# A change to a kernel

A Trainium2 kernel in raw Bass. Each change is traced through the code before it is run; then its result is given, and at the end why.

## The inputs

The reference program's inputs, by name, type and shape:

~~~text
x: float32 [32, 64, 512]
ctx_4096: float32 [32, 64, 512]
g_xattn: float32 [2]
g_ffn: float32 [2]
L0_xattn_Wq: float32 [64, 64]
L0_xattn_bq: float32 [64]
L0_xattn_Wk: float32 [64, 64]
L0_xattn_bk: float32 [64]
L0_xattn_Wv: float32 [64, 64]
L0_xattn_bv: float32 [64]
L0_xattn_Wo: float32 [64, 64]
L0_xattn_bo: float32 [64]
L0_ffn_gate_w: float32 [16, 512]
L0_ffn_w_gate_up: float32 [16, 256, 512]
L0_ffn_w_down: float32 [16, 512, 128]
L0_ffn_shared_w_gate_up: float32 [1024, 512]
L0_ffn_shared_w_down: float32 [512, 512]
L1_xattn_Wq: float32 [64, 64]
L1_xattn_bq: float32 [64]
L1_xattn_Wk: float32 [64, 64]
L1_xattn_bk: float32 [64]
L1_xattn_Wv: float32 [64, 64]
L1_xattn_bv: float32 [64]
L1_xattn_Wo: float32 [64, 64]
L1_xattn_bo: float32 [64]
L1_ffn_qweight: int32 [8, 512, 16]
L1_ffn_lut4: float32 [512, 16]
L1_ffn_lut8: float32 [512, 256]
L1_ffn_bias: float32 [512]
~~~

## The kernel

This version passes the check below. Parts that the changes do not touch are left out, as marked.

~~~python
from contextlib import ExitStack
import concourse.bass as bass
from concourse import mybir
P = 128
B, C, T = 32, 64, 512
TILES = B * C // P
TC = T // P
HEADS0, WINDOW = 8, 16
HD = C // HEADS0
GROUPS = 2 * HEADS0
LEFT = WINDOW // 2
PADDED = T + WINDOW - 1
HEADS1 = 8
LH = T // HEADS1
EXPERTS, EI, SI = 16, 128, 512
SLOT_TILES = 2 * B * C // P + EXPERTS - 1
SLOTS = SLOT_TILES * P
UNROLL = 4
TURNS = (SLOT_TILES + UNROLL - 1) // UNROLL
LAST_TILES = SLOT_TILES - UNROLL * (TURNS - 1)
OF_BUFFER = (SLOT_TILES + 1) // 2, SLOT_TILES // 2
PICK_TURN = 2
WL_BANKS = 0, 1, 6, 7
CODES = 16
EPS = 1e-5
WORK = 10750
ALU = mybir.AluOpType
ACT = mybir.ActivationFunctionType
AX = mybir.AxisListType
F32, F16, I32, U32 = mybir.dt.float32, mybir.dt.float16, mybir.dt.int32, mybir.dt.uint32
CT = 64
CHUNKS = T // CT
STEPS, ROUNDS = 8, 4
QK_STEPS = ((0, 0, 2, 0), (0, 2, 2, 2), (1, 0, 2, 4), (1, 2, 2, 6), (2, 0, 4, 8), (0, 0, 4, 12))
QK_OF_GROUP = 2, 4, 5, 6
SBANK, RBANK, PB_BANKS = 4, 6, 6
AV_SLOTS = (1, 0), (1, 1), (2, 0), (2, 1), (0, 0), (0, 1), (1, 0), (1, 1)
GW = 4
SLOT = GW * T
PAIRED = 6
A_LINKS = 3
R_LINKS = 4
LATE_EXPERTS = 4
def later(i, first=1):
    return not (isinstance(i, int) and i < first)
def follows(i, n):
    return not (isinstance(i, int) and i + n >= TILES)
def build(nc, a):
    ctx = ExitStack()
    with ctx:
        def sb(name, shape, dt=F32):
            return ctx.enter_context(nc.sbuf_tensor(name, shape, dt))
        def sem(name):
            return ctx.enter_context(nc.semaphore(name))
        X = sb("X", [P, TILES, T])
        w_att = sb("w_att", [P, 8, P])
        bias_att = sb("bias_att", [P, 8])
        ident = sb("ident", [P, P])
        gates = sb("gates", [P, 4])
# ... lines 60 to 66 left out
        ctx_t = sb("ctx_t", [P, T])
        xn = sb("xn", [P, T])
        xo = sb("xo", [P, T])
        counts = xo[:, 0:(TILES + 1) * EXPERTS].rearrange("p (i e) -> p i e", e=EXPERTS)
# ... lines 71 to 78 left out
        ps = ctx.enter_context(nc.psum_tensor("ps", [P, 8, 512], F32))
        used = {}
        def carve(area, key, n):
            at = used.get(key, 0)
            used[key] = at + n
            assert used[key] <= area.shape[1], (key, used[key])
            return area[:, at:at + n]
# ... lines 86 to 92 left out
        k_pad = w1(PADDED + 1)
# ... lines 94 to 113 left out
        zr = [w1l(SLOT) for _ in range(3)]
# ... lines 115 to 153 left out
        picked = w2s(4 * T).rearrange("p (o i) -> p o i", o=4)
        to_tile = [t[:, 0:TILES * SLOT_TILES // 2].bitcast(F16).rearrange("p (c s) -> p c s", s=SLOT_TILES) for t in (xn, ctx_t)]
        bits = picked.rearrange("p o i -> p (o i)").bitcast(I32).rearrange("p (b m n) -> p b m n", b=4, n=8)
        w3 = lambda n: carve(w_exp.rearrange("p e n -> p (e n)"), 3, n)
# ... lines 158 to 168 left out
        xfT = w3(T)
        obuf = w3(T)
        m3 = w3(8)
        s3 = w3(8)
        r3 = w3(8)
        bqk = w3(2 * P).rearrange("p (a o) -> p a o", a=2)
        bias_ffn = w3(T)
        x2_rows = nc.dram_tensor("x2_rows", [B * C, T], F32, kind="Internal").ap()
        y_slots = nc.dram_tensor("y_slots", [SLOTS, T], F32, kind="Internal").ap()
        y_rows = y_slots.rearrange("(r s) d -> r s d", s=SLOT_TILES)
        x_rows = a["x"].rearrange("b c t -> (b c) t")
        c_rows = a["ctx"].rearrange("b c t -> (b c) t")
        o_rows = a["out"].rearrange("b c t -> (b c) t")
        S = {}
        for name in """zeroed small_loaded layer1_loaded shared_loaded iota_done ident_done gates_done gbias_done x_loaded ctx_loaded
                experts_loaded stats_ready veps_ready rstd_ready a_normed b_normed normed
                late_loaded
                heads_done heads_turned spread_ready q_projected k_projected v_projected q_copied k_copied v_copied
                qk_done d_done diff_read exp_done p_ready bc_done av_read pairs_added w_done r_read xo2_ready x1_done
                x1_ready a_link x2_stored x2_turned x2T_ready logits_done logits_read r_link routed gated g_done u_done
                tanh_done act_ready act_turned actT_ready down_done xffn_ready ffn_added
                c_link tri_ready counted ranked slots_ready e1_done to_row_ready d_to_tile_ready p_to_tile_ready
                ids_summed ids_ready tables_loaded
                experts_known picked_ready added
                y_col wl_turned wlT_ready const3_loaded gated_bias bias_added q3_done k3_done xn_ready
                qk3_ready v_done v3_copied prT_ready halves_ready half_mixed top_ready s3_done d_link d3_ready e3_done p3_ready pT_done av_done
                xh_ready wo3_done xo3_ready xo3_added xf_turned xfT_ready y3_done out_ready out_stored""".split():
            S[name] = sem(name)
        for u in range(UNROLL):
            S[f"gathered{u}"] = sem(f"gathered{u}")
        for b in range(2):
            for name in "turned xT_ready gu_done th2_done act2_ready act2_turned act2T_ready dn_done ysb_ready y_stored".split():
                S[f"{name}{b}"] = sem(f"{name}{b}")
        for u in range(4):
            for k in range(2):
                S[f"rows{u}{k}_gathered"] = sem(f"rows{u}{k}_gathered")
        s = type("Sems", (), S)
        def S_(name):
            return S[name]
        def windows(t, start, n, step, width):
            return bass.AP(t.tensor, t.offset + start, [list(t.ap[0]), [step, n], [1, width]])
        def chunk_windows(t, start):
            return bass.AP(t.tensor, t.offset + start, [list(t.ap[0]), [CT, 4], [1, GW], [1, CT]])
        def spread_bank(m, c):
            return (2 + 4 * m + c) % PB_BANKS
        def half_slot(n):
            slot, h = AV_SLOTS[n]
            return zr[slot][:, h * (SLOT // 2):(h + 1) * (SLOT // 2)]
        def token_of(h):
            return token[:, h * 8:(h + 1) * 8].unsqueeze(2).unsqueeze(3).broadcast_to([P, TILES // 2, 2, SLOT_TILES])
        N_FIRST = 2 + 2 + 1
        N_LAYER1 = 2
        block = ctx.enter_context(nc.Block())
        @block.sync
        def _(sp):
            def load(dst, src, sm=s.small_loaded):
                sp.dma_start(dst, src).then_inc(sm, 16)
# ... lines 226 to 231 left out
            def load_x(i):
                sp.wait_ge(s.x_loaded, 16 * i)
                sp.dma_start(X[:, bass.ds(i, 1), :], x_rows[bass.ds(i * P, P), :]).then_inc(s.x_loaded, 16)
            def load_ctx(i):
                sp.wait_ge(s.v_projected, i)
                sp.dma_start(ctx_t[:, :], c_rows[bass.ds(i * P, P), :]).then_inc(s.ctx_loaded, 16)
            def load_expert(e, done=s.experts_loaded):
                sp.dma_start(w_exp[:, bass.ds(e, 1), 0:TC * 2 * EI], a["w_gu"][bass.ds(e * P, P), :]).then_inc(done, 16)
                sp.dma_start(w_exp[:, bass.ds(e, 1), TC * 2 * EI:], a["w_dn"][bass.ds(e * P, P), :]).then_inc(done, 16)
            def store_x2(i):
                sp.wait_ge(s.b_normed, i + 1)
                sp.dma_start(x2_rows[bass.ds(i * P, P), :], x2).then_inc(s.x2_stored, 16)
            def turn(i, before=True, expert=True):
                if follows(i, 1):
                    load_ctx(i + 1)
                if expert:
                    load_expert(i)
                if follows(i, 2):
                    load_x(i + 2)
                if before:
                    store_x2(i - 1)
# ... lines 253 to 267 left out
            store_x2(last)
            sp.wait_ge(s.w_done, STEPS * TILES)
            load(lut, a["lut4"], s.tables_loaded)
            load(words, a["words"], s.tables_loaded)
# ... lines 272 to 275 left out
            def store_y(it, u):
                b = u % 2
                sp.wait_ge(S_(f"ysb_ready{b}"), 2 * it + u // 2 + 1)
                sp.dma_start(y_rows[:, bass.ds(UNROLL * it + u, 1), :], ysb[b]).then_inc(S_(f"y_stored{b}"), 16)
# ... lines 280 to 290 left out
            def out_tile(i):
                sp.wait_ge(s.out_ready, i + 1)
                sp.dma_start(o_rows[bass.ds(i * P, P), :], obuf).then_inc(s.out_stored, 16)
            def next_ctx(i):
                sp.wait_ge(s.v_done, i)
                sp.dma_start(ctx_t[:, :], c_rows[bass.ds(i * P, P), :]).then_inc(s.ctx_loaded, 16)
# ... lines 297 to 308 left out
        def _(pool):
            pool.memset(w_att[:, :, :], 0.0).then_inc(s.zeroed, 1)
            pool.memset(consts[:, 0:1], -0.5).then_inc(s.iota_done, 1)
            pool.memset(k_pad, 0.0).then_inc(s.iota_done, 1)
            pool.memset(v_pad, 0.0).then_inc(s.iota_done, 1)
            pool.iota(iota16, pattern=[[1, EXPERTS]], base=0, channel_multiplier=0,
# ... lines 315 to 331 left out
            def root():
                pool.wait_ge(s.stats_ready, 1)
                pool.sem_clear(s.stats_ready)
                pool.tensor_scalar(veps[:, :], mv[:, 1:2], EPS, None, ALU.add).then_inc(s.veps_ready, 1)
                pool.wait_ge(s.veps_ready, 1)
                pool.sem_clear(s.veps_ready)
                pool.tensor_tensor(rstd[:, :], veps[:, :], consts[:, 0:1], ALU.pow).then_inc(s.rstd_ready, 1)
            def add_pairs():
                for n in range(PAIRED):
                    z = half_slot(n)
                    pool.wait_ge(s.av_read, n + 1)
                    pool.tensor_tensor(z[:, 0:SLOT // 4], z[:, 0:SLOT // 4], z[:, SLOT // 4:SLOT // 2],
                                       ALU.add).then_inc(s.pairs_added, 1)
            def add_ffn(i):
                pool.wait_ge(s.xffn_ready, i + 1)
                pool.tensor_tensor(X[:, bass.ds(i, 1), :], X[:, bass.ds(i, 1), :], xffn.unsqueeze(1),
                                   ALU.add).then_inc(s.ffn_added, 1)
            def count(i):
                pool.wait_ge(s.routed, i + 1)
                pool.wait_ge(s.counted, 2 * i + 1)
                pool.tensor_tensor(counts[:, bass.ds(i + 1, 1), :], counts[:, bass.ds(i, 1), :],
                                   onehot[:, bass.ds(i, 1), 0, :], ALU.add).then_inc(s.counted, 1)
                pool.wait_ge(s.r_link, R_LINKS * (i + 1))
                pool.wait_ge(s.counted, 2 * i + 2)
                pool.tensor_tensor(counts[:, bass.ds(i + 1, 1), :], counts[:, bass.ds(i + 1, 1), :],
                                   onehot[:, bass.ds(i, 1), 1, :], ALU.add).then_inc(s.counted, 1)
            def turn(i, before2=True, before=True, after=True):
                if before:
                    root()
                if after:
                    root()
                add_pairs()
                if before2:
                    add_ffn(i - 2)
                if before:
                    count(i - 1)
            root()
            turn(0, before2=False, before=False)
            turn(1, before2=False)
            with pool.Fori(2, TILES - 1) as i:
                turn(i)
            turn(TILES - 1, after=False)
            pool.wait_ge(s.w_done, STEPS * TILES)
            pool.memset(ones, 1.0).then_inc(s.tri_ready, 1)
            pool.memset(tri, 1.0).then_inc(s.tri_ready, 1)
            pool.iota(token, pattern=[[P, TILES]], base=0, channel_multiplier=1,
                      allow_small_or_imprecise_dtypes=True).then_inc(s.tri_ready, 1)
            pool.iota(slot_no, pattern=[[1, SLOT_TILES]], base=0, channel_multiplier=0,
                      allow_small_or_imprecise_dtypes=True).then_inc(s.tri_ready, 1)
            pool.iota(row_no, pattern=[[1, P]], base=0, channel_multiplier=0,
                      allow_small_or_imprecise_dtypes=True).then_inc(s.tri_ready, 1)
            pool.iota(codes, pattern=[[1, CODES]], base=0, channel_multiplier=0,
                      allow_small_or_imprecise_dtypes=True).then_inc(s.tri_ready, 1)
            pool.memset(low_bits.bitcast(mybir.dt.uint8), 1).then_inc(s.tri_ready, 1)
            pool.wait_ge(s.tri_ready, 7)
# ... lines 387 to 389 left out
            root()
            add_ffn(TILES - 2)
            pool.wait_ge(s.p_to_tile_ready, 1)
            pool.tensor_tensor(to_tile[1].rearrange("p (i k) s -> p i k s", k=2), to_tile[1].rearrange("p (i k) s -> p i k s", k=2),
                               token_of(1), ALU.mult).then_inc(s.p_to_tile_ready, 1)
            pool.wait_ge(s.ids_ready, 1)
            pool.wait_ge(s.x2_stored, 16 * TILES)
            pool.wait_ge(s.u_done, TILES)
            def gather_slots(t):
                n, u = divmod(t, UNROLL)
                if n:
                    pool.wait_ge(S_(f"gathered{u}"), 16 * n)
                    pool.wait_ge(S_(f"turned{u % 2}"), 2 * (n - 1) + u // 2 + 1)
                pool.indirect_dma_start(out=xg[u], out_offset=None, in_=x2_rows,
                                        in_offset=bass.IndirectOffsetOnAxis(ap=ids[:, t:t + 1], axis=0)
                                        ).then_inc(S_(f"gathered{u}"), 16)
# ... lines 406 to 413 left out
            def gather(i):
                n, u = divmod(i, 4)
                for k in range(2):
                    if n:
                        pool.wait_ge(S_(f"rows{u}{k}_gathered"), 16 * n)
                    pool.indirect_dma_start(out=yg[:, i, k, :], out_offset=None, in_=y_slots,
                                            in_offset=bass.IndirectOffsetOnAxis(ap=slot_of[:, i, k:k + 1], axis=0)
                                            ).then_inc(S_(f"rows{u}{k}_gathered"), 16)
            def add_bias(i):
                pool.wait_ge(s.normed, i + 1)
                pool.tensor_tensor(X[:, bass.ds(i, 1), :], X[:, bass.ds(i, 1), :], bias_ffn.unsqueeze(1),
                                   ALU.add).then_inc(s.bias_added, 1)
            def turn3(i):
                if follows(i, 2):
# ... lines 428 to 439 left out
            pool.wait_ge(s.gated_bias, 1)
            for i in range(TILES):
                turn3(i)
            root()
            add_bias(TILES - 1)
        @block.scalar
        def _(act_e):
            sc = act_e
            sc.dma_start(gates[:, 0:4], a["gate4"].partition_broadcast(P)).then_inc(s.small_loaded, 16)
            for h in range(2):
                sc.dma_start(bias_att[h * C:(h + 1) * C, :], a["b_att"]).then_inc(s.small_loaded, 16)
            sc.wait_ge(s.small_loaded, 16 * N_FIRST)
            sc.activation(gates[:, :], gates[:, :], ACT.Tanh).then_inc(s.gates_done, 1)
            def turned(i):
                sc.wait_ge(s.x2_turned, i + 1)
                sc.activation(x2T, ps[:, 2, :], ACT.Copy).then_inc(s.x2T_ready, 1)
            def copy_q(i):
                sc.wait_ge(s.q_projected, i + 1)
                sc.activation(q, ps[:, RBANK, :], ACT.Identity, bias=bias_att[:, 0:1]).then_inc(s.q_copied, 1)
            def copy_k(i):
                sc.wait_ge(s.k_projected, i + 1)
                if later(i):
                    sc.wait_ge(s.d_done, 4 * i)
                sc.activation(k_pad[:, LEFT:LEFT + T], ps[:, RBANK + 1, :], ACT.Identity, bias=bias_att[:, 1:2]).then_inc(s.k_copied, 1)
            def copy_v(i):
                sc.wait_ge(s.v_projected, i + 1)
                if later(i):
                    sc.wait_ge(s.w_done, STEPS * i)
                sc.activation(v_pad[:, LEFT:LEFT + T], ps[:, 3, :], ACT.Identity, bias=bias_att[:, 2:3]).then_inc(s.v_copied, 1)
            def gate_swapped(i):
                sc.wait_ge(s.w_done, STEPS * (i + 1))
                if later(i):
                    sc.wait_ge(s.x1_done, i)
                for h in range(2):
                    rows, other = slice(h * C, (h + 1) * C), slice((1 - h) * C, (2 - h) * C)
                    sc.activation(xo2[other], ps[rows, RBANK + 1, :], ACT.Identity, bias=gbias[rows, 0:1],
                                  scale=gates[rows, 0:1]).then_inc(s.xo2_ready, 1)
            def gate(i):
                sc.wait_ge(s.g_done, i + 1)
                if later(i):
                    sc.wait_ge(s.act_ready, i)
                sc.activation(th, ps[:, 0, :], ACT.Tanh, scale=0.5).then_inc(s.tanh_done, 1)
            def exps(i):
                sc.wait_ge(s.diff_read, i + 1)
                sc.activation(ps[:, SBANK:SBANK + 2, :], ps[:, SBANK:SBANK + 2, :], ACT.Exp, scale=HD ** -0.5).then_inc(s.exp_done, 1)
            def gate_ffn(i):
                sc.wait_ge(s.down_done, i + 1)
                if later(i):
                    sc.wait_ge(s.ffn_added, i)
                sc.activation(xffn, ps[:, 0, :], ACT.Copy, scale=gates[:, 2:3]).then_inc(s.xffn_ready, 1)
            def turn(i, before2=True, before=True, after=True):
                if before:
                    gate_swapped(i - 1)
                copy_v(i)
                if before2:
                    gate_ffn(i - 2)
                if before:
                    turned(i - 1)
                exps(i)
                if before:
                    gate(i - 1)
                if after:
                    copy_k(i + 1)
                    copy_q(i + 1)
# ... lines 504 to 522 left out
            def copy_xT(it, u):
                b, k = u % 2, 2 * it + u // 2
                sc.wait_ge(S_(f"turned{b}"), k + 1)
                sc.activation(xT[b], ps[:, b, :], ACT.Copy).then_inc(S_(f"xT_ready{b}"), 1)
            def copy_act2(it, u):
                b, k = u % 2, 2 * it + u // 2
                sc.wait_ge(S_(f"act2_turned{b}"), k + 1)
                sc.activation(act2T[b], ps[:, 2 + b, 0:EI], ACT.Copy).then_inc(S_(f"act2T_ready{b}"), 1)
            def copy_y(it, u):
                b, k = u % 2, 2 * it + u // 2
                sc.wait_ge(S_(f"dn_done{b}"), k + 1)
                if later(it) or u >= 2:
                    sc.wait_ge(S_(f"y_stored{b}"), 16 * k)
                sc.activation(ysb[b], ps[:, 4 + u, :], ACT.Copy).then_inc(S_(f"ysb_ready{b}"), 1)
# ... lines 537 to 557 left out
            def copy_v(i):
                sc.wait_ge(s.v_done, i + 1)
                sc.activation(vv[0], ps[:, 4, :], ACT.Identity, bias=bias_att[:, 6:7]).then_inc(s.v3_copied, 1)
                for h in range(2):
                    rows, other = slice(h * C, (h + 1) * C), slice((1 - h) * C, (2 - h) * C)
                    sc.activation(vv[1][other], ps[rows, 4, :], ACT.Identity,
                                  bias=bias_att[rows, 6:7]).then_inc(s.v3_copied, 1)
            def copy_xf(i):
                sc.wait_ge(s.xf_turned, i + 1)
                sc.activation(xfT, ps[:, 5, :], ACT.Copy).then_inc(s.xfT_ready, 1)
# ... lines 568 to 597 left out
        def _(dve):
            def part_statistics(src):
                dve.bn_stats(stats[:, :], src).then_inc(s.halves_ready, 1)
            def aggregate():
                dve.wait_ge(s.halves_ready, 1)
                dve.sem_clear(s.halves_ready)
                dve.bn_aggr(mv[:, :], stats[:, :]).then_inc(s.stats_ready, 1)
            def statistics(src):
                part_statistics(src)
                aggregate()
            def root_in():
                dve.wait_ge(s.rstd_ready, 1)
                dve.sem_clear(s.rstd_ready)
            def normalise(src, out, done):
                dve.tensor_scalar(out, src, mv[:, 0:1], rstd[:, :], ALU.subtract, ALU.mult).then_inc(done, 1)
            def row_tile(i):
                return X[:, bass.ds(i, 1), :].squeeze(1)
            sv = ps[:, SBANK:SBANK + 2, :].rearrange("p b (w t) -> p (b w) t", t=CT)
            dv = diff.rearrange("p (w t) -> p w t", t=CT)
            def per_window(t):
                return t.unsqueeze(1).broadcast_to([P, WINDOW, CT])
            def qk(i, n):
                slot, at, nw, w = QK_STEPS[n]
                if n == 0:
                    dve.wait_ge(s.q_copied, i + 1)
                    dve.wait_ge(s.k_copied, i + 1)
                if n == 0 and later(i):
                    dve.wait_ge(s.w_done, STEPS * i - 2)
                if n == 2 and later(i):
                    dve.wait_ge(s.w_done, STEPS * i)
                if n == 5:
                    dve.wait_ge(s.d_done, 4 * i + 1)
                dve.tensor_tensor(zr[slot][:, at * T:(at + nw) * T].rearrange("p (w t) -> p w t", w=nw),
                                  q.unsqueeze(1).broadcast_to([P, nw, T]), windows(k_pad, w, nw, 1, T),
                                  ALU.mult).then_inc(s.qk_done, 1)
            def scores_max(i):
                dve.wait_ge(s.d_done, 4 * (i + 1))
                dve.tensor_reduce(smax, sv.rearrange("p w t -> p t w"), AX.X, ALU.max).then_inc(s.a_link, 1)
                dve.wait_ge(s.a_link, A_LINKS * i + 1)
                dve.tensor_tensor(sv, sv, per_window(smax), ALU.subtract).then_inc(s.diff_read, 1)
            def sum_exps(i):
                dve.wait_ge(s.exp_done, i + 1)
                dve.tensor_reduce(ssum, sv.rearrange("p w t -> p t w"), AX.X, ALU.add).then_inc(s.a_link, 1)
            def invert_sums(i):
                dve.wait_ge(s.a_link, A_LINKS * i + 2)
                dve.reciprocal(srec, ssum).then_inc(s.a_link, 1)
            def normalise_exps(i):
                dve.wait_ge(s.a_link, A_LINKS * (i + 1))
                dve.tensor_tensor(dv, sv, per_window(srec), ALU.mult).then_inc(s.p_ready, 1)
            def av(i, n):
                m, par = divmod(n, 2)
                if n == 0:
                    dve.wait_ge(s.v_copied, i + 1)
                if n >= 6:
                    dve.wait_ge(s.w_done, STEPS * i + n - 5)
                bank = spread_bank(m, 2 * par)
                dve.wait_ge(s.bc_done, ROUNDS * i + m + 1)
                dve.tensor_tensor(half_slot(n).rearrange("p (w c t) -> p c w t", w=GW, c=4),
                                  ps[:, bank:bank + 2, :].rearrange("p b (h w t) -> p (b h) w t", h=2, w=GW),
                                  chunk_windows(v_pad, 4 * CT * par + GW * m), ALU.mult).then_inc(s.av_read, 1)
            def residual(i):
                dve.wait_ge(s.w_done, STEPS * (i + 1))
                dve.scalar_tensor_tensor(X[:, bass.ds(i, 1), :], ps[:, RBANK:RBANK + 1, :], gates[:, 0:1], X[:, bass.ds(i, 1), :],
                                         ALU.mult, ALU.add).then_inc(s.r_read, 1)
                dve.wait_ge(s.r_read, i + 1)
                dve.wait_ge(s.xo2_ready, 2 * (i + 1))
                dve.tensor_tensor(X[:, bass.ds(i, 1), :], X[:, bass.ds(i, 1), :], xo2.unsqueeze(1),
                                  ALU.add).then_inc(s.x1_ready, 1)
                dve.wait_ge(s.x1_ready, 1)
                dve.sem_clear(s.x1_ready)
                statistics(row_tile(i))
            def finish_residual(i):
                root_in()
                dve.sem_inc(s.x1_done, 1)
                if later(i):
                    dve.wait_ge(s.x2_stored, 16 * i)
                    dve.wait_ge(s.x2_turned, i)
                normalise(row_tile(i), x2, s.b_normed)
            def start(i):
                dve.wait_ge(s.x_loaded, 16 * (i + 1))
                dve.tensor_copy(held[:, :], consts[:, 0:1])
                part_statistics(row_tile(i))
            def finish_start(i):
                root_in()
                if later(i):
                    dve.wait_ge(s.q_projected, i)
                normalise(row_tile(i), xn[:, :], s.a_normed)
            def copy_logits(i):
                dve.wait_ge(s.logits_done, i + 1)
                dve.tensor_copy(lg, ps[:, 3, 0:EXPERTS]).then_inc(s.logits_read, 1)
            def top_logits(i):
                dve.wait_ge(s.logits_read, i + 1)
                dve.tensor_copy(held[:, :], lg[:, 0:1])
                dve.max(top, lg).then_inc(s.top_ready, 1)
            def top_experts(i):
                dve.wait_ge(s.top_ready, 1)
                dve.sem_clear(s.top_ready)
                dve.max_index(topi, top, lg).then_inc(s.r_link, 1)
                dve.tensor_tensor(margin[:, bass.ds(i, 1)], top[:, 1:2], top[:, 0:1], ALU.subtract).then_inc(s.r_link, 1)
            def expert_numbers(i):
                dve.wait_ge(s.r_link, R_LINKS * i + 2)
                dve.tensor_copy(topf, topi[:, 0:2]).then_inc(s.r_link, 1)
            def mark_experts(i):
                dve.wait_ge(s.r_link, R_LINKS * i + 3)
                for k in range(2):
                    dve.tensor_scalar(onehot[:, bass.ds(i, 1), k, :].squeeze(1), iota16, topf[:, k:k + 1], None,
                                      ALU.is_equal).then_inc(s.r_link if k else s.routed, 1)
            def gate_in(i):
                dve.wait_ge(s.tanh_done, i + 1)
                dve.scalar_tensor_tensor(th, th, 1.0, ps[:, 0, :], ALU.add, ALU.mult).then_inc(s.gated, 1)
            def up_in(i):
                dve.wait_ge(s.gated, i + 1)
                dve.wait_ge(s.u_done, i + 1)
                if later(i):
                    dve.wait_ge(s.down_done, i)
                dve.scalar_tensor_tensor(actT, th, 0.5, ps[:, 1, :], ALU.mult, ALU.mult).then_inc(s.act_ready, 1)
            dve.wait_ge(s.iota_done, 4)
            def turn(i, before=True, after=True):
                qk(i, 0)
                qk(i, 1)
                if before:
                    residual(i - 1)
                qk(i, 2)
                qk(i, 3)
                if before:
                    finish_residual(i - 1)
                for n in range(4, len(QK_STEPS)):
                    qk(i, n)
                if after:
                    start(i + 1)
                    aggregate()
                scores_max(i)
                if after:
                    finish_start(i + 1)
                if before:
                    copy_logits(i - 1)
                    top_logits(i - 1)
                sum_exps(i)
                if before:
                    gate_in(i - 1)
                invert_sums(i)
                normalise_exps(i)
                if before:
                    up_in(i - 1)
                    top_experts(i - 1)
                    expert_numbers(i - 1)
                    mark_experts(i - 1)
                for n in range(STEPS):
                    av(i, n)
# ... lines 747 to 750 left out
            for n in range(2):
                dve.tensor_tensor(gbias[:, n:n + 1], bias_att[:, 4 * n + 3:4 * n + 4], gates[:, n:n + 1],
                                  ALU.mult).then_inc(s.gbias_done, 1)
            turn(0, before=False)
            with dve.Fori(1, TILES - 1) as i:
# ... lines 756 to 762 left out
            def link(ins):
                links[0] += 1
                ins.then_inc(s.c_link, 1)
                dve.wait_ge(s.c_link, links[0])
# ... lines 767 to 796 left out
            dve.scalar_tensor_tensor(slot_of[:, :, :].rearrange("p i k -> p (i k)"), rowf, float(SLOT_TILES), base,
                                     ALU.mult, ALU.add).then_inc(s.slots_ready, 1)
            def rows_of(g):
                c = slice(8 * g, 8 * (g + 1))
                dve.tensor_tensor(to_row[:, c, :], row_no.unsqueeze(1).broadcast_to([P, 8, P]),
                                  rowf[:, c].unsqueeze(2).broadcast_to([P, 8, P]), ALU.is_equal).then_inc(s.to_row_ready, 1)
            rows_of(0)
            for h in range(2):
# ... lines 805 to 808 left out
            dve.tensor_tensor(to_tile[0].rearrange("p (i k) s -> p i k s", k=2), to_tile[0].rearrange("p (i k) s -> p i k s", k=2),
                              token_of(0), ALU.mult).then_inc(s.d_to_tile_ready, 1)
            for g in range(1, 4):
                rows_of(g)
# ... lines 813 to 816 left out
            for at in range(0, SLOT_TILES, 32):
# ... lines 818 to 821 left out
                link(dve.tensor_reduce(exp_of[0:1, at:at + n], am, AX.X, ALU.add))
            dve.tensor_scalar(exp_id[0:1, 1:1 + SLOT_TILES], exp_of[0:1, :], -1.0, None, ALU.add).then_inc(s.experts_known, 1)
            dve.wait_ge(s.down_done, TILES)
            dve.wait_ge(s.ffn_added, TILES)
            def gate_expert(it, u):
                b, k = u % 2, 2 * it + u // 2
                dve.wait_ge(S_(f"th2_done{b}"), k + 1)
                dve.scalar_tensor_tensor(th2[b], th2[b], 1.0, ps[:, 2 + b, 0:EI], ALU.add, ALU.mult).then_inc(S_(f"act2_ready{b}"), 1)
                dve.wait_ge(S_(f"act2_ready{b}"), 2 * k + 1)
                dve.scalar_tensor_tensor(act2[b], th2[b], 0.5, ps[:, 2 + b, EI:2 * EI], ALU.mult, ALU.mult).then_inc(S_(f"act2_ready{b}"), 1)
            def take_bits(shifts):
                for sh in shifts:
                    ins = dve.scalar_tensor_tensor(bits[:, :, :, sh].rearrange("p b m -> p (b m)"), words.rearrange("p b o w -> p (b o w)"), sh,
                                                   low_bits.broadcast_to([P, 4 * 4 * 16]),
                                                   ALU.logical_shift_right, ALU.bitwise_and)
                return ins
            def join_bits(b):
                link(dve.scalar_tensor_tensor(bits[:, 0], bits[:, b], b, bits[:, 0],
                                              ALU.logical_shift_left, ALU.bitwise_or))
# ... lines 841 to 863 left out
            def pick(c):
                dve.wait_ge(s.added, c + 1)
                dve.scalar_tensor_tensor(picked, code, codes[:, bass.ds(c, 1)],
                                         lut[:, :, bass.ds(c, 1)].broadcast_to([P, 4, T]),
                                         ALU.is_equal, ALU.mult).then_inc(s.picked_ready, 1)
            def add_picked(c):
                dve.wait_ge(s.picked_ready, c + 1)
                dve.tensor_tensor(wl, wl, picked, ALU.add).then_inc(s.added, 1)
            with dve.Fori(PICK_TURN, PICK_TURN + CODES // 2) as it:
                for u in range(UNROLL):
# ... lines 874 to 878 left out
            dve.wait_ge(s.const3_loaded, 16 * 5)
            dve.tensor_scalar(bias_ffn, bias_ffn, gates[:, 3:4], None, ALU.mult).then_inc(s.gated_bias, 1)
            def mix(i, n, u):
                for k in range(2):
# ... lines 883 to 886 left out
                    dve.scalar_tensor_tensor(X[:, bass.ds(i, 1), :], yg[:, bass.ds(i, 1), k, :], comb[:, k, bass.ds(i, 1)],
                                             X[:, bass.ds(i, 1), :], ALU.mult, ALU.add).then_inc(s.half_mixed, 1)
                dve.wait_ge(s.half_mixed, 1)
                dve.sem_clear(s.half_mixed)
                statistics(row_tile(i))
            def finish_mix(i):
                root_in()
                if later(i):
                    dve.wait_ge(s.q3_done, i)
                normalise(row_tile(i), xn[:, :], s.xn_ready)
            def copy_qk(i, m):
                dve.wait_ge((s.q3_done, s.k3_done)[m], i + 1)
                dve.tensor_tensor((qT, kT)[m].rearrange("p (j o) -> p j o", j=TC),
                                  ps[:, 2 + m, :].rearrange("p (j o) -> p j o", j=TC),
                                  bqk[:, m, :].unsqueeze(1).broadcast_to([P, TC, P]), ALU.add).then_inc(s.qk3_ready, 1)
            s3v = ps[:, 0:2, 0:4 * C].rearrange("p f (j e) -> p f j e", e=C)
            d3v = pr.rearrange("p (j f e) -> p f j e", f=2, e=C)
            def per_head(t):
                return t.rearrange("p (f j) -> p f j", f=2).unsqueeze(3).broadcast_to([P, 2, 4, C])
            def finish(i):
                dve.wait_ge(s.bias_added, i + 1)
                dve.wait_ge(s.y3_done, i + 1)
                if later(i):
                    dve.wait_ge(s.out_stored, 16 * i)
                dve.scalar_tensor_tensor(obuf.unsqueeze(1), ps[:, 7:8, :], gates[:, 3:4], X[:, bass.ds(i, 1), :],
                                         ALU.mult, ALU.add).then_inc(s.out_ready, 1)
            def residual3(i):
                dve.wait_ge(s.xo3_ready, i + 1)
                dve.tensor_tensor(X[:, bass.ds(i, 1), :], X[:, bass.ds(i, 1), :], xo[:, :].unsqueeze(1),
                                  ALU.add).then_inc(s.x1_ready, 1)
                dve.wait_ge(s.x1_ready, 1)
                dve.sem_clear(s.x1_ready)
                dve.sem_inc(s.xo3_added, 1)
                statistics(row_tile(i))
            def finish_residual3(i):
                root_in()
                if later(i):
                    dve.wait_ge(s.xf_turned, i)
                normalise(row_tile(i), xf, s.normed)
            def turn3(i, n, u):
# ... lines 927 to 932 left out
                dve.wait_ge(s.e3_done, i + 1)
                dve.tensor_reduce(s3, d3v, AX.X, ALU.add).then_inc(s.d_link, 1)
                dve.wait_ge(s.d_link, 3 * i + 2)
                dve.reciprocal(r3, s3).then_inc(s.d_link, 1)
                dve.wait_ge(s.d_link, 3 * i + 3)
                dve.tensor_tensor(d3v, d3v, per_head(r3), ALU.mult).then_inc(s.p3_ready, 1)
                if follows(i, 2):
                    finish_mix(i + 2)
# ... lines 941 to 958 left out
                for u in range(4):
                    turn3(4 * n + 2 + u, n + 1, u)
            for i in range(TILES - 2, TILES):
                turn3(i, 0, 0)
            residual3(TILES - 1)
            finish(TILES - 2)
            finish_residual3(TILES - 1)
            finish(TILES - 1)
        @block.tensor
        def _(pe):
            def mm(out, lhsT, rhs, start=True, stop=True, **kw):
                return pe.matmul(out, lhsT, rhs, start=start, stop=stop, **kw)
            def turn4(out, src, done):
                for j in range(4):
                    ins = pe.transpose(out[:, j * P:(j + 1) * P], src[:, j * P:(j + 1) * P], ident[:, :])
                ins.then_inc(done, 1)
            def project_q(i):
                pe.wait_ge(s.a_normed, i + 1)
                if later(i, 2):
                    pe.wait_ge(s.r_read, i - 1)
                mm(ps[:, RBANK, :], w_att[:, 0, :], xn[:, :]).then_inc(s.q_projected, 1)
            def project_k(i):
                pe.wait_ge(s.ctx_loaded, 16 * (i + 1))
                if later(i, 2):
                    pe.wait_ge(s.xo2_ready, 2 * (i - 1))
                mm(ps[:, RBANK + 1, :], w_att[:, 1, :], ctx_t[:, :]).then_inc(s.k_projected, 1)
            def project_v(i):
                mm(ps[:, 3, :], w_att[:, 2, :], ctx_t[:, :]).then_inc(s.v_projected, 1)
            def scores(i, g):
                pe.wait_ge(s.qk_done, QK_OF_GROUP[g])
                if g == 3:
                    pe.sem_clear(s.qk_done)
                slot = zr[g % 3].rearrange("p (w t) -> p w t", w=GW)
                for f in range(2):
                    for c in range(4):
                        at = (2 * c + f) * CT
                        ins = mm(ps[32 * c:32 * (c + 1), SBANK + g // 2, g % 2 * GW * CT:(g % 2 + 1) * GW * CT],
                                 heads[:, f, 0, :], slot[:, :, at:at + CT], f == 0, f == 1)
                ins.then_inc(s.d_done, 1)
            def spread_round(m):
                for f in range(2):
                    for c in range(4):
                        rows = slice(32 * c, 32 * (c + 1))
                        ins = mm(ps[:, spread_bank(m, c), f * GW * CT:(f + 1) * GW * CT], spread[rows, f, :],
                                 diff[rows, m * GW * CT:(m + 1) * GW * CT])
                ins.then_inc(s.bc_done, 1)
            def out_step(n):
                par = n % 2
                if n < PAIRED:
                    pe.wait_ge(s.pairs_added, n + 1)
                    if n == PAIRED - 1:
                        pe.sem_clear(s.pairs_added)
                else:
                    pe.wait_ge(s.av_read, n + 1)
                    if n == STEPS - 1:
                        pe.sem_clear(s.av_read)
                last_w = GW // 2 if n < PAIRED else GW
                for w in range(last_w):
                    for r in range(2):
                        rows = slice(r * C, (r + 1) * C)
                        to = r if w % 2 == 0 else 1 - r
                        ins = mm(ps[to * C:(to + 1) * C, RBANK + w % 2, par * 4 * CT:(par + 1) * 4 * CT],
                                 w_att[rows, 3, rows], half_slot(n)[rows, w * 4 * CT:(w + 1) * 4 * CT],
                                 n == 0 and w < 2, n == STEPS - 1 and w >= 2)
                ins.then_inc(s.w_done, 1)
            def outputs(i, after):
                pe.wait_ge(s.p_ready, 1)
                pe.sem_clear(s.p_ready)
                spread_round(0)
                if after:
                    pe.wait_ge(s.q_copied, i + 2)
                    pe.wait_ge(s.k_copied, i + 2)
                for m in range(1, ROUNDS):
                    pe.wait_ge(s.av_read, 2 * m - 1)
                    spread_round(m)
                    for n in ((0,), (1, 2), (3, 4, 5, 6, 7))[m - 1]:
                        out_step(n)
            def turn_x2(i):
                pe.wait_ge(s.b_normed, i + 1)
                turn4(ps[:, 2, :], x2, s.x2_turned)
            def route(i):
                pe.wait_ge(s.x2T_ready, i + 1)
                for k in range(TC):
                    ins = mm(ps[:, 3, 0:EXPERTS], x2T[:, k * P:(k + 1) * P], w_router[:, k, :], k == 0, k == TC - 1)
                ins.then_inc(s.logits_done, 1)
            def gate_up(i, half, f):
                if f == 0 and half == 0 and later(i):
                    pe.wait_ge(s.xffn_ready, i)
                for k in range(TC):
                    at = half * SI + f * P
                    ins = mm(ps[:, half, f * P:(f + 1) * P], w_sgu[:, k, at:at + P], x2T[:, k * P:(k + 1) * P],
                             k == 0, k == TC - 1)
                if f == 3:
                    ins.then_inc(s.u_done if half else s.g_done, 1)
            def down(i, f):
                if f == 0:
                    pe.wait_ge(s.act_ready, i + 1)
                ins = mm(ps[:, 0, :], actT[:, f * P:(f + 1) * P], w_sdn[:, f, :], f == 0, f == 3)
                if f == 3:
                    ins.then_inc(s.down_done, 1)
            pe.wait_ge(s.small_loaded, 16 * N_FIRST)
            pe.wait_ge(s.ident_done, 2)
            def turn(i, before2=True, before=True, after=True):
                project_v(i)
                scores(i, 0)
                if before2:
                    for f in range(4):
                        down(i - 2, f)
                scores(i, 1)
                if before:
                    turn_x2(i - 1)
                if after:
                    project_k(i + 1)
                if before:
                    pe.wait_ge(s.v_copied, i + 1)
                    route(i - 1)
                scores(i, 2)
                if before:
                    gate_up(i - 1, 0, 0)
                scores(i, 3)
                if before:
                    for f in range(1, 4):
                        gate_up(i - 1, 0, f)
                    for f in range(4):
                        gate_up(i - 1, 1, f)
                if after:
                    project_q(i + 1)
                outputs(i, after)
            project_q(0)
            project_k(0)
            pe.wait_ge(s.heads_done, 7)
            for f in range(2):
                pe.transpose(ps[:, 0, f * P:(f + 1) * P], heads[:, f, :, :].rearrange("p g j -> p (g j)"),
                             ident[:, :]).then_inc(s.heads_turned, 1)
            pe.wait_ge(s.spread_ready, 2)
            turn(0, before2=False, before=False)
            pe.wait_ge(s.shared_loaded, 16 * 3)
            turn(1, before2=False)
            with pe.Fori(2, TILES - 1) as i:
                turn(i)
            turn(TILES - 1, after=False)
            for f in range(4):
                down(TILES - 2, f)
            pe.wait_ge(s.tri_ready, 8)
            pe.wait_ge(s.counted, 2 * TILES - 1)
            def ranks(i, n, start):
                out = ps[:, 4, i * EXPERTS:(i + n) * EXPERTS].rearrange("p (i e) -> p i e", e=EXPERTS)
                for k in range(2):
                    mm(out, tri, onehot[:, i:i + n, k, :], start and k == 0, False)
                mm(out, ones, counts[:, i:i + n, :], False, False)
            ranks(0, TILES - 1, True)
            turn_x2(TILES - 1)
            route(TILES - 1)
            for f in range(2):
                gate_up(TILES - 1, 0, f)
            pe.wait_ge(s.c_link, 2)
            ranks(TILES - 1, 1, False)
            mm(ps[:, 4, TILES * EXPERTS:(TILES + 1) * EXPERTS], ones, counts[:, TILES, :], False, True).then_inc(s.ranked, 1)
            for f in range(2, 4):
                gate_up(TILES - 1, 0, f)
            for f in range(4):
                gate_up(TILES - 1, 1, f)
            for c in range(2 * TILES):
                half, at = divmod(c, TILES)
                if c % 8 == 0:
                    pe.wait_ge(s.to_row_ready, c // 8 + 1)
# ... lines 1125 to 1134 left out
            def turn_xg(it, u):
                b = u % 2
                pe.wait_ge(S_(f"gathered{u}"), 16 * (it + 1))
                turn4(ps[:, b, :], xg[u], S_(f"turned{b}"))
            def turn_act2(it, u):
                b, k = u % 2, 2 * it + u // 2
                if later(it):
                    pe.wait_ge(S_(f"ysb_ready{b}"), k - 1)
                pe.wait_ge(S_(f"act2_ready{b}"), 2 * k + 2)
                pe.transpose(ps[:, 2 + b, 0:EI], act2[b], ident[:, :]).then_inc(S_(f"act2_turned{b}"), 1)
            def expert_of(it, u):
                return pe.value_load(exp_id[0:1, bass.ds(UNROLL * it + u + 1, 1)], min_val=0, max_val=EXPERTS - 1)
            def expert_gu(it, u, e):
                b, k = u % 2, 2 * it + u // 2
                pe.wait_ge(S_(f"xT_ready{b}"), k + 1)
                for k in range(TC):
                    ins = mm(ps[:, 2 + b, 0:2 * EI], xT[b][:, k * P:(k + 1) * P],
                             w_gu[:, bass.ds(e, 1), k, :], k == 0, k == TC - 1)
                ins.then_inc(S_(f"gu_done{b}"), 1)
            def expert_down(it, u, e):
                b, k = u % 2, 2 * it + u // 2
                pe.wait_ge(S_(f"act2T_ready{b}"), k + 1)
                mm(ps[:, 4 + u, :], act2T[b], w_dn[:, bass.ds(e, 1), :]).then_inc(S_(f"dn_done{b}"), 1)
            turn_xg(0, 0)
            pe.wait_ge(s.late_loaded, 16 * 2 * LATE_EXPERTS)
# ... lines 1160 to 1171 left out
            def q3(i):
                pe.wait_ge(s.xn_ready, i + 1)
                for j in range(TC):
                    ins = mm(ps[:, 2, j * P:(j + 1) * P], xn[:, j * P:(j + 1) * P], w_att[:, 4, :])
                ins.then_inc(s.q3_done, 1)
            def k3(i):
                pe.wait_ge(s.ctx_loaded, 16 * (TILES + 1 + i))
                for j in range(TC):
                    ins = mm(ps[:, 3, j * P:(j + 1) * P], ctx_t[:, j * P:(j + 1) * P], w_att[:, 5, :])
                ins.then_inc(s.k3_done, 1)
            def v3(i):
                if later(i):
                    pe.wait_ge(s.v3_copied, 3 * i)
                mm(ps[:, 4, :], w_att[:, 6, :], ctx_t[:, :]).then_inc(s.v_done, 1)
            def scores(i):
                pe.wait_ge(s.qk3_ready, 2)
                pe.sem_clear(s.qk3_ready)
                for j in range(TC):
                    for f in range(2):
                        rows = slice(f * LH, (f + 1) * LH)
                        for b in range(2):
                            at = slice(j * P + b * C, j * P + (b + 1) * C)
                            ins = mm(ps[b * C:(b + 1) * C, f, j * C:(j + 1) * C], qT[rows, at], kT[rows, at])
                ins.then_inc(s.s3_done, 1)
            def turn_p(i):
                if later(i):
                    pe.wait_ge(s.xo3_ready, i)
                pe.wait_ge(s.p3_ready, i + 1)
                turn4(ps[:, 6, :], pr, s.pT_done)
# ... lines 1201 to 1214 left out
            def wo3(i):
                pe.wait_ge(s.xh_ready, i + 1)
                mm(ps[:, 6, :], w_att[:, 7, :], xh).then_inc(s.wo3_done, 1)
            def turn_xf(i):
                pe.wait_ge(s.normed, i + 1)
                turn4(ps[:, 5, :], xf, s.xf_turned)
# ... lines 1221 to 1267 left out
_NAMES = ["x", "ctx", "gate4", "w_att0", "w_att1", "b_att", "bq1", "bk1", "w_router", "w_sgu", "w_sdn",
          "w_gu", "w_dn", "lut4", "words", "bias"]
def kernel(**inputs):
# ... lines 1271 to 1274 left out
    def by_rows(w, chunks):
        return w.T.reshape(chunks, P, w.shape[0]).transpose(1, 0, 2)
# ... lines 1277 to 1292 left out
    for name in _NAMES:
        t = np.ascontiguousarray(laid[name])
        arrays[f"in_{name}"] = t
        aps[name] = nc.dram_tensor(f"in_{name}", t.shape, mybir.dt.from_np(t.dtype), kind="ExternalInput").ap()
    aps["out"] = nc.dram_tensor("out_0", (B, C, T), F32, kind="ExternalOutput").ap()
# ... lines 1298 to 1301 left out
~~~

## The check

Each version is built for the chip and then run in the instruction-level simulator with its race detector on. The run must end, and the outputs must be finite and agree with the reference within bounds. A version can fail by a data race, a semaphore race, a deadlock, NaN or inf, wrong values, a read of memory that it has not written, or a refusal by the build. The simulator fills memory that was never written with NaN and refuses most reads of bytes that still belong to an earlier tile. The race detector takes semaphore waits and drains, with what follows from them, as order. Queue order serves between TensorE's matmuls and transposes, except in the row-tile case below; on another engine it does not order a compute instruction's write after an earlier compute instruction's read, whatever the distance. It also counts as data races, when nothing orders them, two engines on one PSUM bank and 32-partition quadrant, reads included; two matmuls from different row tiles of one tiling mode into one bank and quadrant; and two Pool instructions in which different Q7 cores both read or both write the same 16 partitions, the cores being counted from each operand's start partition. A wait on an engine's compute instruction covers its earlier compute instructions. Most reads of SBUF or PSUM bytes last written under another tensor's name are refused, padding included.

## Change 1, to the kernel above

~~~diff
--- before.py
+++ after.py
@@ -31,8 +31,11 @@
 CT = 64
 CHUNKS = T // CT
 STEPS, ROUNDS = 8, 4
-QK_STEPS = ((0, 0, 2, 0), (0, 2, 2, 2), (1, 0, 2, 4), (1, 2, 2, 6), (2, 0, 4, 8), (0, 0, 4, 12))
-QK_OF_GROUP = 2, 4, 5, 6
+QK_STEPS = ((0, 0, 2, 0), (0, 2, 2, 2), (1, 0, 2, 4), (1, 2, 2, 6), (0, 0, 4, 12))
+QK_OF_GROUP = 2, 4, 0, 5
+SLOT_OF_GROUP = 0, 1, 2, 0
+POOL_GROUP, POOL_SLOT = 2, 2
+QBANK = 1
 SBANK, RBANK, PB_BANKS = 4, 6, 6
 AV_SLOTS = (1, 0), (1, 1), (2, 0), (2, 1), (0, 0), (0, 1), (1, 0), (1, 1)
 GW = 4
@@ -184,7 +187,7 @@
                 experts_loaded stats_ready veps_ready rstd_ready a_normed b_normed normed
                 late_loaded
                 heads_done heads_turned spread_ready q_projected k_projected v_projected q_copied k_copied v_copied
-                qk_done d_done diff_read exp_done p_ready bc_done av_read pairs_added w_done r_read xo2_ready x1_done
+                qk_done pool_qk_done d_done diff_read exp_done p_ready bc_done av_read pairs_added w_done r_read xo2_ready x1_done
                 x1_ready a_link x2_stored x2_turned x2T_ready logits_done logits_read r_link routed gated g_done u_done
                 tanh_done act_ready act_turned actT_ready down_done xffn_ready ffn_added
                 c_link tri_ready counted ranked slots_ready e1_done to_row_ready d_to_tile_ready p_to_tile_ready
@@ -355,16 +358,27 @@
                 pool.wait_ge(s.counted, 2 * i + 2)
                 pool.tensor_tensor(counts[:, bass.ds(i + 1, 1), :], counts[:, bass.ds(i + 1, 1), :],
                                    onehot[:, bass.ds(i, 1), 1, :], ALU.add).then_inc(s.counted, 1)
+            def multiply_windows(i):
+                z = zr[POOL_SLOT]
+                pool.wait_ge(s.q_copied, i + 1)
+                pool.wait_ge(s.k_copied, i + 1)
+                if later(i):
+                    pool.wait_ge(s.w_done, STEPS * i - 4)
+                for n in range(GW):
+                    at = POOL_GROUP * GW + n
+                    pool.tensor_tensor(z[:, n * T:(n + 1) * T], q, k_pad[:, at:at + T], ALU.mult).then_inc(s.pool_qk_done, 1)
             def turn(i, before2=True, before=True, after=True):
+                multiply_windows(i)
                 if before:
                     root()
+                if before2:
+                    pool.wait_ge(s.b_normed, i)
+                    add_ffn(i - 2)
                 if after:
                     root()
-                add_pairs()
-                if before2:
-                    add_ffn(i - 2)
                 if before:
                     count(i - 1)
+                add_pairs()
             root()
             turn(0, before2=False, before=False)
             turn(1, before2=False)
@@ -455,7 +469,7 @@
                 sc.activation(x2T, ps[:, 2, :], ACT.Copy).then_inc(s.x2T_ready, 1)
             def copy_q(i):
                 sc.wait_ge(s.q_projected, i + 1)
-                sc.activation(q, ps[:, RBANK, :], ACT.Identity, bias=bias_att[:, 0:1]).then_inc(s.q_copied, 1)
+                sc.activation(q, ps[:, QBANK, :], ACT.Identity, bias=bias_att[:, 0:1]).then_inc(s.q_copied, 1)
             def copy_k(i):
                 sc.wait_ge(s.k_projected, i + 1)
                 if later(i):
@@ -625,11 +639,11 @@
                     dve.wait_ge(s.w_done, STEPS * i - 2)
                 if n == 2 and later(i):
                     dve.wait_ge(s.w_done, STEPS * i)
-                if n == 5:
+                if n == 4:
                     dve.wait_ge(s.d_done, 4 * i + 1)
-                dve.tensor_tensor(zr[slot][:, at * T:(at + nw) * T].rearrange("p (w t) -> p w t", w=nw),
-                                  q.unsqueeze(1).broadcast_to([P, nw, T]), windows(k_pad, w, nw, 1, T),
-                                  ALU.mult).then_inc(s.qk_done, 1)
+                dve.scalar_tensor_tensor(zr[slot][:, at * T:(at + nw) * T].rearrange("p (w t) -> p w t", w=nw),
+                                         ps[:, QBANK, :].unsqueeze(1).broadcast_to([P, nw, T]), bias_att[:, 0:1],
+                                         windows(k_pad, w, nw, 1, T), ALU.add, ALU.mult).then_inc(s.qk_done, 1)
             def scores_max(i):
                 dve.wait_ge(s.d_done, 4 * (i + 1))
                 dve.tensor_reduce(smax, sv.rearrange("p w t -> p t w"), AX.X, ALU.max).then_inc(s.a_link, 1)
@@ -974,9 +988,9 @@
                 ins.then_inc(done, 1)
             def project_q(i):
                 pe.wait_ge(s.a_normed, i + 1)
-                if later(i, 2):
-                    pe.wait_ge(s.r_read, i - 1)
-                mm(ps[:, RBANK, :], w_att[:, 0, :], xn[:, :]).then_inc(s.q_projected, 1)
+                if later(i):
+                    pe.wait_ge(s.av_read, STEPS - 2)
+                mm(ps[:, QBANK, :], w_att[:, 0, :], xn[:, :]).then_inc(s.q_projected, 1)
             def project_k(i):
                 pe.wait_ge(s.ctx_loaded, 16 * (i + 1))
                 if later(i, 2):
@@ -985,10 +999,14 @@
             def project_v(i):
                 mm(ps[:, 3, :], w_att[:, 2, :], ctx_t[:, :]).then_inc(s.v_projected, 1)
             def scores(i, g):
-                pe.wait_ge(s.qk_done, QK_OF_GROUP[g])
+                if g == POOL_GROUP:
+                    pe.wait_ge(s.pool_qk_done, GW)
+                    pe.sem_clear(s.pool_qk_done)
+                else:
+                    pe.wait_ge(s.qk_done, QK_OF_GROUP[g])
                 if g == 3:
                     pe.sem_clear(s.qk_done)
-                slot = zr[g % 3].rearrange("p (w t) -> p w t", w=GW)
+                slot = zr[SLOT_OF_GROUP[g]].rearrange("p (w t) -> p w t", w=GW)
                 for f in range(2):
                     for c in range(4):
                         at = (2 * c + f) * CT
@@ -1026,12 +1044,13 @@
                 pe.sem_clear(s.p_ready)
                 spread_round(0)
                 if after:
-                    pe.wait_ge(s.q_copied, i + 2)
                     pe.wait_ge(s.k_copied, i + 2)
                 for m in range(1, ROUNDS):
                     pe.wait_ge(s.av_read, 2 * m - 1)
                     spread_round(m)
                     for n in ((0,), (1, 2), (3, 4, 5, 6, 7))[m - 1]:
+                        if n == PAIRED - 1 and after:
+                            project_q(i + 1)
                         out_step(n)
             def turn_x2(i):
                 pe.wait_ge(s.b_normed, i + 1)
@@ -1065,6 +1084,7 @@
                     for f in range(4):
                         down(i - 2, f)
                 scores(i, 1)
+                scores(i, 2)
                 if before:
                     turn_x2(i - 1)
                 if after:
@@ -1072,17 +1092,12 @@
                 if before:
                     pe.wait_ge(s.v_copied, i + 1)
                     route(i - 1)
-                scores(i, 2)
-                if before:
-                    gate_up(i - 1, 0, 0)
                 scores(i, 3)
                 if before:
-                    for f in range(1, 4):
+                    for f in range(4):
                         gate_up(i - 1, 0, f)
                     for f in range(4):
                         gate_up(i - 1, 1, f)
-                if after:
-                    project_q(i + 1)
                 outputs(i, after)
             project_q(0)
             project_k(0)
~~~

### Trace

1. The diff, hunk by hunk.
 - Constants: `QK_STEPS` drops (2, 0, 4, 8), `QK_OF_GROUP` becomes 2, 4, 0, 5, and `SLOT_OF_GROUP`, `POOL_GROUP`, `POOL_SLOT` and `QBANK = 1` are new.
 - Semaphores: `pool_qk_done` is added.
 - Pool: `multiply_windows` writes `zr[2]` from `q` and `k_pad`; `add_ffn` moves up behind a `b_normed` wait, and `add_pairs` moves last.
 - ACT: `copy_q` reads bank 1.
 - DVE: `qk` becomes `scalar_tensor_tensor` on bank 1, `bias_att` and `k_pad`; the `d_done` wait moves to n == 4.
 - PE: `project_q` writes bank 1, with its `r_read` wait replaced by `av_read` 6.
 - PE: `scores` has a Pool branch and a slot table.
 - PE: `outputs` loses the `q_copied` wait and gains `project_q(i + 1)` before `out_step(5)`.
 - PE: `scores(i, 2)` moves up and `gate_up(i - 1, 0, 0)` moves down.

2. Group arithmetic. DVE steps 0 and 1 fill slot 0 with windows 0–3, 2 and 3 fill slot 1 with 4–7, and step 4 refills slot 0 with 12–15. Pool fills slot 2 with 8–11, one window per instruction. Groups 0, 1 and 3 wait for 2, 4 and 5 increments; five DVE steps exist. The highest Pool slice of `k_pad` is 11:523, within its 528 columns. `d_done` still counts groups in order 0, 1, 2, 3, so `4 * i + 1` at n == 4 means group 0 has released slot 0.

3. Is slot 2 free when Pool writes it? `AV_SLOTS` puts av steps 2 and 3 there. `out_step(3)` of tile i−1 raises `w_done` to 8(i−1)+4 = 8i−4, exactly the wait: 4 for i = 1, 52 for i = 7, 116 for i = 15. That out step waited for `pairs_added` 4, so Pool's own reads and writes in `add_pairs` are also ordered by a semaphore, not queue order. In the other direction, DVE's av 2 comes after `scores_max`, which waits for `d_done` 4(i+1), past group 2. Closed.

4. Are `q` and `k_pad` safe under the new reader? Pool waits for `q_copied` and `k_copied` i+1. `copy_k(i+1)` waits for `d_done` 4(i+1), which follows group 2's wait for four `pool_qk_done`. `copy_q(i+1)` needs `project_q(i+1)`, behind the same group on PE. The zero margins of `k_pad` come from Pool's memset; PE's first projection follows `ident_done`, and Pool's first `root()` needs DVE statistics, with DVE held by `iota_done` 4 before its turns. The producer lines of `ident_done` and the DVE start lines are left out; what is printed gives no gap.

5. Bank 1 over a turn. `spread_bank` gives round 0 banks 2–5, round 1 banks 0–3, round 2 banks 4, 5, 0, 1, and round 3 banks 2–5. Bank 1 is read by av 2 (banks 0, 1) and av 5 (banks 0, 1). The sixth `av_read` is av 5, and `project_q(i+1)` waits for 6 = `STEPS - 2`. `up_in(i-1)`, which also reads bank 1, precedes the av steps on DVE. Round 3 has been issued by then and does not touch bank 1. The spread matmuls use 32-row tiles, but their bank 1 writes are behind that semaphore chain, so no row-tile pair overlaps.

6. Next occupant of bank 1. ACT reads it in `copy_q`; DVE's first `qk` waits for `q_copied`, so the two readers do not meet, as the Trainium skill's PSUM page requires even for two reads. PE writes in between go to banks 6, 7 (out steps), 3, 4, 5, 0, 2 and 7. `gate_up(i-1, 1, f)` writes bank 1 only after `scores(i, 3)` waited for `qk_done` 5, and all five DVE reads are finished. At the start, the head transposes use bank 0. No conflict remains.

7. Does dropping `r_read` expose bank 6? `out_step(0)` of turn i writes bank 6; `residual(i-1)` reads it. That step waits for `pairs_added` 1, which follows Pool's wait on av 0, behind `residual(i-1)` on DVE. Bank 7 keeps the `xo2_ready` wait in `project_k` and the `k_copied` i+2 wait. That `k_copied` also covers ACT's earlier `gate`, `turned` and `copy_v` reads, so removing the `q_copied` wait loses only bank 6's old copy. `out_step(0)` with start clears both 64-partition halves of banks 6 and 7, so accumulation does not depend on the former projection there.

8. Semaphore clears. `qk_done` and `pool_qk_done` are cleared by PE before `project_q(i+1)`; the next increments wait for `q_copied` i+2, hence after the clear. `av_read` is cleared at `out_step(7)`, after `pairs_added` 6 shows that Pool's six waits passed; the new wait for 6 is earlier on PE itself. Each of these has a single producing engine. A rough count of all names is under 150.

9. Is there a cycle? `project_q(i+1)` now stands among the out steps and needs av 5 and `a_normed` i+2. Av 4 and 5 need round 2, already issued; av 6 needs only `out_step(0)`. `finish_start(i+1)` precedes av on DVE and needs Pool's second root. Before that root Pool wants `b_normed` i, produced after its first root, and `xffn_ready` i−1, which needs `down(i-2)` after `scores(i, 0)`. That score group needs DVE steps 0 and 1 only. `gate_ffn` needs `copy_v(i)` and earlier `w_done` 8i. `count(i-1)` before `add_pairs` needs `mark_experts(i-1)`, printed before av on DVE. `scores(i, 2)` needs Pool's multiplies, which lead its turn and wait only on the former turn. For i = 2, `b_normed` 2 comes from tile 1; turn 15 has neither the second root nor a `project_q(i+1)`. No loop is found.

10. Operand rules. The DVE form has one PSUM tensor, one SBUF tensor and an SBUF [P, 1] scalar; the Trainium skill's PSUM page allows one PSUM tensor input and does not count pointer scalars. Pool's operands are all SBUF, starting at partition 0, so its cores keep to their own partitions. `bias_att` is loaded before `q_copied` can rise, since ACT waits for all five small loads. (q_psum + bias) · window equals the former product.

11. Moved `add_ffn`. It writes X tile i−2; DVE is on tiles i−1 and i+1, and `b_normed` i covers tile i−2's normalisation. `rstd` is rewritten only after `stats_ready`, which follows DVE's prior `normalise`. `gate_up(i-1, 0, 0)` keeps its `xffn_ready` wait for bank 0.

12. Weighing. The riskiest new access is `project_q(i+1)` writing bank 1 in the midst of the out steps; `pe.wait_ge(s.av_read, STEPS - 2)` closes it, and `qk_done` 5 closes its later reuse. The residual uncertainty lies in set-up lines left out. The forecast is that the check is passed.

Verdict before the run: it passes the check (chance of passing: 88 in 100).

### Result

The version passed the check. It also gave the right result on a Trainium2 chip.

## Why change 1 passed

A near version failed with a data race:

~~~text
PsumBankConflict: PSUM bank conflict (core 0): DVE READ(ps) and the earlier Activation READ(ps) both use PSUM bank 1, partitions 0-31, and nothing orders them: the earlier instruction is Activation instruction #6 and engine DVE is only synchronized with Activation instructions through #5.
Prior Instruction I-1140 : ACT Activation wait:S[q_projected]>=1 out=[dt.float32@work_set:[[10750, 128], [1, 512]]] in=[dt.float32@ps_set+512:[[4096, 128], [1, 512]], dt.float32@bias_att_set:[[8, 128], [1, 1]], 1, 0] func=ActivationFunctionType.Identity  update:S[q_copied]++1
[cut]
~~~

From that version to this one:

~~~diff
--- before.py
+++ after.py
@@ -634,5 +634,5 @@
                 slot, at, nw, w = QK_STEPS[n]
                 if n == 0:
-                    dve.wait_ge(s.q_projected, i + 1)
+                    dve.wait_ge(s.q_copied, i + 1)
                     dve.wait_ge(s.k_copied, i + 1)
                 if n == 0 and later(i):
~~~

The place most likely to break is the new second reader of the projection. `copy_q` on ACT reads `ps[:, QBANK, :]`, bank 1, and the changed `qk` on DVE now reads the same bank instead of the copied `q`. Two reads of one bank and quadrant by different engines already count as a conflict. The check's rules, the message and the Trainium skill's PSUM page agree on that.

`dve.wait_ge(s.q_copied, i + 1)` at n == 0 keeps the two apart. ACT raises that semaphore when its copy completes, and DVE's later steps follow the wait.

The near version waited there for `q_projected` instead, which shows only that PE has written the bank. ACT's copy and DVE's read could then run together. Its message names that pair: Activation I-1140, which waits for `q_projected` and updates `q_copied`, against a DVE read of bank 1, with DVE synchronised only through Activation instruction #5 while the copy is #6.

Before the change DVE's `q_copied` wait protected its read of the SBUF tensor `q`; DVE no longer reads `q`, and the wait now separates two PSUM readers. PE's next projection into bank 1 is held by `pe.wait_ge(s.av_read, STEPS - 2)`, the sixth increment, from av 5. What happens without that line: not run.

The trace in hindsight. Step 6 decided it: "DVE's first `qk` waits for `q_copied`, so the two readers do not meet" is the very line the near version lacked, though step 12 ranked the `project_q` write as riskier.

Step 9 is false in "av 6 needs only `out_step(0)`". With n = 6, m is 3, so av 6 also waits for `bc_done` 4i + 4, round 3. That round is issued before `project_q(i+1)`, which needs av 5 and not av 6, so no cycle follows.

Step 4 rested partly on left-out lines for start-up. The simulator pass settles that doubt for the check, and the chip run gave the right result.

To carry over. When a change makes a second engine read a PSUM bank directly instead of an SBUF copy, check that it waits for the first reader's completion and not merely for the matmul that wrote the bank.
